# A change to a kernel

A Trainium2 kernel in Tile for eight cores. Each change is traced through the code before it is run; then its result is given, and at the end why.

## The inputs

From the reference program:

~~~python
kernel_name = 'mk_macaron_d1_jaxref_r8_2fffa6'
~~~

The reference program's inputs, by name, type and shape, before any split over the cores:

~~~text
L0_attn_hidden_states: bfloat16 [8, 256, 512]
L0_attn_Wq: bfloat16 [4096, 512]
L0_attn_Wk: bfloat16 [1024, 512]
L0_attn_Wv: bfloat16 [1024, 512]
L0_attn_Wo: bfloat16 [512, 4096]
L0_ffn_router_w: bfloat16 [512, 16]
L0_ffn_router_b: bfloat16 [16]
L0_ffn_router_bias: bfloat16 [16]
L0_ffn_ew1: bfloat16 [16, 512, 128]
L0_ffn_eb1: bfloat16 [16, 128]
L0_ffn_ew2: bfloat16 [16, 512, 128]
L0_ffn_eb2: bfloat16 [16, 128]
L0_ffn_ew3: bfloat16 [16, 128, 512]
L0_ffn_eb3: bfloat16 [16, 512]
L0_ffn_sw1: bfloat16 [512, 256]
L0_ffn_sb1: bfloat16 [256]
L0_ffn_sw2: bfloat16 [512, 256]
L0_ffn_sb2: bfloat16 [256]
L0_ffn_sw3: bfloat16 [256, 512]
L0_ffn_sb3: bfloat16 [512]
~~~

## The kernel

This version passes the check below.

~~~python
import numpy as np
import ml_dtypes
import concourse.tile as tile
import concourse.bass as bass
from concourse import mybir
from concourse.kernels.custom_comms.operand import get_peer_info
from concourse.libnrt import PhysicalAddress, logical_to_physical_core_id
BF = mybir.dt.bfloat16
F32 = mybir.dt.float32
U32 = mybir.dt.uint32
I32 = mybir.dt.int32
ACTF = mybir.ActivationFunctionType
ALU = mybir.AluOpType
AX = mybir.AxisListType
ET = mybir.EngineType
S, E, H, KV, D = 256, 512, 32, 8, 128
NE, INTER, SI = 16, 128, 256
WARM0, WARM1, WARM2, WARM3 = 40, 4, 26, 5
DM = 6
NS = 5
SCALE = 1.0 / float(np.sqrt(D))
NEG = -1e30
WHY = "an index that max_index found in a row of 16"
WHYN = "a count of 16 flags"
def input_shard_spec():
    return {"L0_attn_hidden_states": (("core_a", "core_b", "hbm"), None, None)}
def kernel(tc, ins, outs):
    nc = tc.nc
    out = outs[0]
    x_in = ins["L0_attn_hidden_states"]
    def I(k):
        h = ins["L0_ffn_" + k]
        return h[tuple(slice(None) for _ in h.shape)]
    Wq, Wk, Wv, Wo = (ins["L0_attn_W" + c] for c in "qkvo")
    inv = 1.0 / (10000.0 ** (np.arange(0, D, 2, dtype=np.float32) / D))
    ang = np.arange(S, dtype=np.float32)[None, :] * inv[:, None]
    ang = np.concatenate([ang, ang], 0)
    sgn = np.concatenate([np.ones((64, 1)), -np.ones((64, 1))], 0)
    tabs = np.stack([np.cos(ang), np.sin(ang) * sgn], 1).astype(ml_dtypes.bfloat16)
    tabs_d = nc.inline_tensor(tabs, name="rope_tabs")
    ii = np.arange(128)
    mA = np.where(ii[None, :] >= ii[:, None], 0.0, NEG)
    mB = np.where(ii[None, :] <= ii[:, None], 0.0, NEG)
    eye = np.eye(128)
    io = np.concatenate([np.tile(np.arange(16)[None], (128, 1)), np.arange(128)[:, None], np.full((128, 1), -0.5)], 1)
    cst = np.concatenate([eye, np.ones((128, 16)), 2 * eye, io, 0.5 * eye, 4 * eye], 1).astype(ml_dtypes.bfloat16)
    cst_d = nc.inline_tensor(cst, name="cst_tab")
    msk = np.concatenate([np.tile(mA, 4), np.tile(mB, 4)], 1).astype(ml_dtypes.bfloat16)
    msk_d = nc.inline_tensor(msk, name="msk_tab")
    with (
        tc.sbuf_pool(name="w", bufs=1) as W,
        tc.sbuf_pool(name="a", bufs=1) as A,
        tc.sbuf_pool(name="t", bufs=2) as T,
        tc.psum_pool(name="ps", bufs=4) as PS,
        tc.psum_pool(name="tp", bufs=2) as PT,
        tc.psum_pool(name="acc", bufs=2) as PA,
    ):
        zero = W.tile([128, 128], BF, name="zero")
        nc.vector.memset(zero[:], 0.0)
        tiny = W.tile([128, 1], F32, name="tiny")
        nc.scalar.activation(tiny[:], zero[:, 0:1], ACTF.Exp)
        x = [A.tile([128, E], BF, name=f"x{t}") for t in range(2)]
        for t in range(2):
            nc.sync.dma_start(x[t][:], x_in[0, t * 128:(t + 1) * 128, :])
        cs = W.tile([128, 546], BF, name="cs")
        nc.sync.dma_start(cs[:], cst_d[:])
        ident, ones, ident2, identh, ident4 = cs[:, 0:128], cs[:, 128:144], cs[:, 144:272], cs[:, 290:418], cs[:, 418:546]
        rw = W.tile([128, 4, NE], BF, name="rw")
        nc.sync.dma_start(rw[:], I("router_w").rearrange("(p c) e -> p c e", c=4))
        rbb = W.tile([128, 2, NE], BF, name="rbb")
        nc.sync.dma_start(rbb[:, 0, :], I("router_b")[None, :].broadcast_to([128, NE]))
        nc.sync.dma_start(rbb[:, 1, :], I("router_bias")[None, :].broadcast_to([128, NE]))
        iot = W.tile([128, 18], F32, name="iot")
        nc.gpsimd.tensor_copy(iot[:], cs[:, 272:290])
        iota, iotap = iot[:, 0:16], iot[0:16, 16:17]
        mhalf_t = W.tile([128, 1], F32, name="mhalf")
        nc.vector.memset(mhalf_t[:], -0.5)
        mhalf = mhalf_t[:]
        sb = W.tile([2, 2, 128], BF, name="sb")
        nc.gpsimd.dma_start(sb[:, 0, :], I("sb1").rearrange("(a b) -> a b", b=128))
        nc.gpsimd.dma_start(sb[:, 1, :], I("sb2").rearrange("(a b) -> a b", b=128))
        sw1 = W.tile([128, 4, SI], BF, name="sw1")
        sw2 = W.tile([128, 4, SI], BF, name="sw2")
        sw3 = W.tile([128, 2, E], BF, name="sw3")
        nc.sync.dma_start(sw1[:], I("sw1").rearrange("(p c) i -> p c i", c=4))
        nc.sync.dma_start(sw2[:], I("sw2").rearrange("(p c) i -> p c i", c=4))
        nc.sync.dma_start(sw3[:], I("sw3").rearrange("(k p) e -> p k e", p=128))
        eb = W.tile([16, 2, 128], BF, name="eb")
        nc.sync.dma_start(eb[:, 0, :], I("eb1"))
        nc.sync.dma_start(eb[:, 1, :], I("eb2"))
        b3 = W.tile([17, E], BF, name="b3")
        nc.sync.dma_start(b3[0:16, :], I("eb3"))
        nc.sync.dma_start(b3[16:17, :], I("sb3")[None, :])
        b3x2 = W.tile([17, E], BF, name="b3x2")
        msk_t = W.tile([128, 1024], BF, name="msk")
        mask = [msk_t[:, 0:512], msk_t[:, 512:1024]]
        tabs_t = W.tile([128, 2, S], BF, name="tabs")
        big = W.tile([128, 3, NE, E], BF, name="big")
        bigf = big[:].rearrange("p a b c -> p (a b c)")
        WvT = bigf[:, 0:4096].rearrange("p (c n) -> p c n", c=4)
        WkT = bigf[:, 4096:8192].rearrange("p (c n) -> p c n", c=4)
        WqT = [bigf[:, 8192 + 2048 * g:8192 + 2048 * (g + 1)].rearrange("p (c n) -> p c n", c=4) for g in range(KV)]
        WoT = W.tile([128, KV, 4, E], BF, name="WoT")
        nc.sync.dma_start_transpose(WvT, Wv[:, :])
        def load_attn_weights():
            nc.sync.dma_start_transpose(WkT, Wk[:, :])
            for g in range(KV + 4):
                if g < KV:
                    nc.sync.dma_start_transpose(WqT[g], Wq[g * 512:(g + 1) * 512, :])
                if g == 0:
                    nc.sync.dma_start(tabs_t[:], tabs_d[:])
                    nc.sync.dma_start(msk_t[:], msk_d[:])
                if g >= 4:
                    nc.sync.dma_start_transpose(WoT[:, g - 4], Wo[:, (g - 4) * 512:(g - 3) * 512])
        def psum(shape, dt, name):
            return PS.tile(shape, dt, name=name, tag="ps")
        def warm(n):
            wp = psum([128, 128], F32, "warm")
            for _ in range(n):
                nc.tensor.matmul(wp[:], lhsT=zero[:], rhs=zero[:], start=True, stop=True)
        warm(WARM0)
        sbT = W.tile([128, 4], F32, name="sbT")
        sbh = W.tile([128, 2], F32, name="sbh")
        def shared_bias():
            sb_ps = psum([128, 4], F32, "sb_ps")
            for j in range(2):
                nc.tensor.matmul(sb_ps[:, 2 * j:2 * j + 2], lhsT=sb[:, j, :], rhs=ident[0:2, 0:2], start=True, stop=True)
            nc.vector.tensor_copy(sbT[:], sb_ps[:])
            nc.vector.tensor_scalar(sbh[:], sb_ps[:, 0:2], 0.5, None, ALU.mult)
        def layernorm_steps(src, strided, dst, eps=1e-5, copy=None, on_act=False):
            st = T.tile([128, 6], F32, name="st")
            nc.vector.bn_stats(st[:], src)
            if copy is not None:
                nc.scalar.copy(copy, src)
                src = copy
            if on_act:
                yield
            mv = T.tile([128, 2], F32, name="mv")
            nc.vector.bn_aggr(mv[:], st[:])
            ve = T.tile([128, 1], F32, name="ve")
            nc.vector.tensor_scalar(ve[:], mv[:, 1:2], eps, None, ALU.add)
            yield
            rstd = T.tile([128, 1], F32, name="rstd")
            nc.gpsimd.tensor_tensor(rstd[:], ve[:], mhalf, ALU.pow)
            yield
            xn = T.tile([128, E], BF, name="xn")
            nc.vector.tensor_scalar(xn[:], src, mv[:, 0:1], rstd[:], ALU.subtract, ALU.mult)
            yield
            tp = PT.tile([128, 4, 128], BF, name="tpx", tag="tp")
            for c in range(4):
                src_c = xn[:].rearrange("p (q c) -> p c q", c=4)[:, c, :] if strided else xn[:, c * 128:(c + 1) * 128]
                nc.tensor.transpose(tp[:, c, :], src_c, ident)
            yield
            (nc.scalar.copy if on_act else nc.vector.tensor_copy)(dst, tp[:])
            yield
        class FFN:
            def __init__(self, srcs, tag, resident, copies=None, steps=False):
                self.steps = self.route(srcs, tag, resident, copies or [None] * len(srcs))
                self.hs = [[] for _ in srcs]
                self.acc = [None] * len(srcs)
                if not steps:
                    for _ in self.steps:
                        pass
            def route(self, srcs, tag, resident, copies):
                self.nt, self.tag, self.resident = nt, _, _ = len(srcs), tag, resident
                self.n = n = 128 * nt
                self.xT = A.tile([128, 4, n], BF, name="xT_" + tag)
                self.gT = A.tile([17, n], BF, name="gT_" + tag)
                lns = [layernorm_steps(srcs[t], True, self.xT[:, :, t * 128:(t + 1) * 128], copy=copies[t]) for t in range(nt)]
                for _ in range(5):
                    for ln in lns:
                        next(ln)
                    yield
                lg = psum([128, nt, NE], F32, "lg")
                for t in range(nt):
                    for c in range(4):
                        nc.tensor.matmul(lg[:, t, :], lhsT=self.xT[:, c, t * 128:(t + 1) * 128], rhs=rw[:, c, :],
                                         start=(c == 0), stop=(c == 3))
                yield "logits"
                l = T.tile([128, nt, NE], F32, name="l" + str(nt))
                nc.vector.tensor_tensor(l[:], lg[:], rbb[:, 0:1, :].broadcast_to([128, nt, NE]), ALU.add)
                nm = T.tile([128, nt], F32, name="nm" + str(nt))
                nc.vector.tensor_reduce(nm[:], l[:], axis=AX.X, op=ALU.max, negate=True)
                yield "maxed"
                ex = T.tile([128, nt, NE], F32, name="ex" + str(nt))
                sm = T.tile([128, nt], F32, name="sm" + str(nt))
                for t in range(nt):
                    nc.scalar.activation(ex[:, t, :], l[:, t, :], ACTF.Exp, bias=nm[:, t:t + 1], accum_out=sm[:, t:t + 1])
                yield
                rs = T.tile([128, nt], F32, name="rs" + str(nt))
                nc.vector.reciprocal(rs[:], sm[:])
                sc = T.tile([128, nt, NE], F32, name="sc" + str(nt))
                m8 = T.tile([128, nt, 8], F32, name="m8" + str(nt))
                i8 = T.tile([128, nt, 8], U32, name="i8" + str(nt))
                for t in range(nt):
                    nc.vector.scalar_tensor_tensor(sc[:, t, :], ex[:, t, :], rs[:, t:t + 1], rbb[:, 1, :], ALU.mult, ALU.add)
                for t in range(nt):
                    nc.vector.max(m8[:, t, :], sc[:, t, :])
                for t in range(nt):
                    nc.vector.max_index(i8[:, t, :], m8[:, t, :], sc[:, t, :])
                oh = T.tile([128, nt, 2, NE], BF, name="oh" + str(nt))
                nc.vector.tensor_tensor(oh[:], iota[:, None, None, :].broadcast_to([128, nt, 2, NE]),
                                        i8[:, :, 0:2, None].broadcast_to([128, nt, 2, NE]), ALU.is_equal)
                nz = T.tile([128, nt, NE], BF, name="nz" + str(nt))
                nc.vector.tensor_tensor(nz[:], oh[:, :, 0, :], oh[:, :, 1, :], ALU.add)
                yield
                cn = psum([16, NE], F32, "cn")
                for t in range(nt):
                    nc.tensor.matmul(cn[:], lhsT=ones, rhs=nz[:, t, :], start=(t == 0), stop=(t == nt - 1))
                gab = T.tile([128, nt, 2, NE], F32, name="gab" + str(nt))
                nc.vector.tensor_tensor(gab[:], oh[:], m8[:, :, 0:2, None].broadcast_to([128, nt, 2, NE]), ALU.mult)
                gate = T.tile([128, nt, 17], BF, name="gate" + str(nt))
                nc.gpsimd.memset(gate[:, :, 16:17], 1.0)
                nc.vector.tensor_tensor(gate[:, :, 0:16], gab[:, :, 0, :], gab[:, :, 1, :], ALU.add)
                yield "counted"
                key = T.tile([16, NE], F32, name="key")
                nc.vector.scalar_tensor_tensor(key[:], cn[:], 32.0, iota[0:16, :], ALU.mult, ALU.add)
                self.ixlo = A.tile([16, 8], U32, name="ixlo_" + tag)
                self.idx = idx = A.tile([16, 16], U32, name="idx_" + tag)
                k8 = T.tile([16, 8], F32, name="k8")
                nc.vector.max(k8[:], key[:])
                nc.vector.max_index(self.ixlo[:], k8[:], key[:])
                self.regs = {}
                key2 = T.tile([16, NE], F32, name="key2")
                nc.vector.match_replace(key2[:], k8[:], key[:], -1.0)
                self.nf = T.tile([16, NE], F32, name="nf")
                nact = T.tile([16, 1], F32, name="nact")
                nc.vector.tensor_scalar(self.nf[:], key[:], 31.5, 0.0, ALU.is_gt, ALU.add, accum_out=nact[:])
                k8b = T.tile([16, 8], F32, name="k8b")
                nc.vector.max(k8b[:], key2[:])
                self.ni = A.tile([16, 1], I32, name="ni_" + tag)
                nc.vector.tensor_copy(self.ni[:], nact[:])
                nc.vector.max_index(idx[:, 8:16], k8b[:], key2[:])
                nc.vector.tensor_copy(idx[:, 0:8], self.ixlo[:])
                self.P = A.tile([16, 16], BF, name="P_" + tag)
                nc.vector.tensor_scalar(self.P[:], idx[:], iotap, None, ALU.is_equal)
                yield "ranked"
                gps = PT.tile([17, n], BF, name="gps", tag="tp")
                for t in range(nt):
                    nc.tensor.transpose(gps[:, t * 128:(t + 1) * 128], gate[:, t, :], ident)
                self.G = A.tile([128, NE, n], BF, name="G_" + tag, tag={"f1": "qT", "f20": "G", "f21": "kT"}[tag])
                yield
                bps = psum([128, 2, 16], F32, "bps")
                for j in range(2):
                    nc.tensor.matmul(bps[:, j, :], lhsT=eb[:, j, :], rhs=self.P[:], start=True, stop=True)
                nc.vector.tensor_copy(self.gT[:], gps[:])
                yield
                self.bT = A.tile([128, 2, 16], F32, name="bT_" + tag)
                nc.vector.tensor_copy(self.bT[:], bps[:])
                self.bh = A.tile([128, 16], F32, name="bh_" + tag)
                nc.vector.tensor_scalar(self.bh[:], bps[:, 0, :], 0.5, None, ALU.mult)
                self.w = {}
            def load_regs(self, s0, n):
                _, vals = nc.values_load_multi_w_load_instructions(
                    (self.ixlo if s0 + n <= 8 else self.idx)[0:1, s0:s0 + n], engines=[ET.PE] if self.resident else [ET.SP], min_val=0,
                    max_val=NE - 1, skip_runtime_bounds_check_because=WHY)
                for j, v in enumerate(vals):
                    self.regs[s0 + j] = v
                    if self.resident:
                        self.w[s0 + j] = [big[:, k, bass.ds(v, 1), :].rearrange("p o i -> p (o i)") for k in range(3)]
            def load(self, s, e=None):
                e = self.regs[s] if e is None else e
                w = W.tile([128, 3, E], BF, name=f"slot{s}_{self.tag}", tag=f"sl{s}")
                for j, nm in enumerate(("ew1", "ew2")):
                    nc.sync.dma_start(w[:, j, :].rearrange("p (c i) -> p c i", c=4),
                                  I(nm)[bass.ds(e, 1)].rearrange("o (p c) i -> p (o c) i", c=4))
                self.last_load = nc.sync.dma_start(w[:, 2, :], I("ew3")[bass.ds(e, 1)].rearrange("o p e -> p (o e)"))
                self.w[s] = [w[:, k, :] for k in range(3)]
            def gates(self, s0, ns):
                n = self.n
                per = 512 // n
                for s in range(s0, s0 + ns, per):
                    per = min(per, s0 + ns - s)
                    gp = psum([128, per, n], F32, "gp")
                    for j in range(per):
                        nc.tensor.matmul(gp[:, j, :], lhsT=self.P[:, s + j:s + j + 1].broadcast_to([16, 128]),
                                         rhs=self.gT[0:16, :], start=True, stop=True)
                    nc.scalar.copy(self.G[:, s:s + per, :], gp[:])
            def hidden(self, ts, w1, w2, bh, b1, b2, w3, g, spread=False):
                lo, n = ts[0] * 128, 128 * len(ts)
                hp = psum([128, 2, n], F32, "hp")
                for j, w in enumerate((w1, w2)):
                    for c in range(4):
                        nc.tensor.matmul(hp[:, j, :], lhsT=w(c), rhs=self.xT[:, c, lo:lo + n],
                                         start=(c == 0), stop=(c == 3))
                if not self.resident:
                    s1 = T.tile([128, n], BF, name="s1", bufs=2)
                    nc.scalar.activation(s1[:], hp[:, 0, :], ACTF.Silu, bias=b1)
                    return ts, hp, s1, None, b2, w3, g
                za = T.tile([128, n], F32, name="za", bufs=3)
                nc.scalar.activation(za[:], hp[:, 0, :], ACTF.Identity, bias=b1)
                if g is not None:
                    gz = T.tile([128, n], F32, name="gz", bufs=3)
                    nc.gpsimd.tensor_tensor(gz[:], za[:], g, ALU.mult)
                    za = gz
                th = T.tile([128, n], F32, name="th", bufs=3)
                nc.scalar.activation(th[:], hp[:, 0, :], ACTF.Tanh, bias=bh, scale=0.5)
                if spread:
                    hb = T.tile([128, n], F32, name="hb", bufs=2)
                    nc.scalar.activation(hb[:], hp[:, 1, :], ACTF.Identity, bias=b2)
                    u = T.tile([128, n], F32, name="zz", bufs=2)
                    nc.gpsimd.tensor_tensor(u[:], za[:], hb[:], ALU.mult)
                    return ts, None, u, th, b2, w3, None
                return ts, hp, za, th, b2, w3, None
            def hidden_fin(self, unit):
                ts, hp, ag, th, b2, w3, g = unit
                n = 128 * len(ts)
                if th is not None and hp is None:
                    u = ag
                elif th is not None:
                    u = T.tile([128, n], F32, name="zz", bufs=2)
                    nc.vector.scalar_tensor_tensor(u[:], hp[:, 1, :], b2, ag[:], ALU.add, ALU.mult)
                hh = T.tile([128, n], BF, name="hh", tag="hh" if g is not None else "hhs", bufs=4)
                if th is not None:
                    nc.vector.scalar_tensor_tensor(hh[:], th[:], 1.0, u[:], ALU.add, ALU.mult)
                else:
                    nc.vector.scalar_tensor_tensor(hh[:], hp[:, 1, :], b2, ag[:], ALU.add, ALU.mult)
                if g is not None:
                    hg = T.tile([128, n], BF, name="hg", bufs=5)
                    nc.vector.tensor_tensor(hg[:], hh[:], g, ALU.mult)
                    hh = hg
                for j, t in enumerate(ts):
                    self.hs[t].append((hh[:, j * 128:(j + 1) * 128], w3))
            def down(self, t, stop=False):
                for k, (hh, w3) in enumerate(self.hs[t]):
                    nc.tensor.matmul(self.acc[t][:], lhsT=hh, rhs=w3, start=False,
                                     stop=stop and k == len(self.hs[t]) - 1)
                self.hs[t] = []
            def shared(self, ts, k):
                for t in ts:
                    if self.acc[t] is None:
                        self.acc[t] = PA.tile([128, E], F32, name="facc", tag="acc")
                return self.hidden(ts, lambda c: sw1[:, c, k * 128:(k + 1) * 128], lambda c: sw2[:, c, k * 128:(k + 1) * 128],
                                   sbh[:, k:k + 1], sbT[:, k:k + 1], sbT[:, 2 + k:3 + k], sw3[:, k, :], None)
            def slot(self, ts, s, spread=False):
                w = self.w[s]
                return self.hidden(ts, lambda c: w[0][:, c * 128:(c + 1) * 128], lambda c: w[1][:, c * 128:(c + 1) * 128],
                                   self.bh[:, s:s + 1], self.bT[:, 0, s:s + 1], self.bT[:, 1, s:s + 1], w[2],
                                   self.G[:, s, ts[0] * 128:(ts[-1] + 1) * 128], spread)
            def any_slot(self, i):
                Ps = T.tile([16, 1], BF, name="Ps")
                nc.vector.tensor_copy(Ps[:], self.P[:, bass.ds(i, 1)])
                bs = T.tile([128, 3], F32, name="bs")
                for j in range(2):
                    nc.vector.tensor_copy(bs[:, j:j + 1], self.bT[:, j, bass.ds(i, 1)])
                nc.vector.tensor_copy(bs[:, 2:3], self.bh[:, bass.ds(i, 1)])
                ix = T.tile([1, 1], U32, name="ix")
                nc.vector.tensor_copy(ix[:], self.idx[0:1, bass.ds(i, 1)])
                e = nc.values_load(ix[0:1, 0:1], engines=[ET.PE] if self.resident else [ET.SP], min_val=0,
                                   max_val=NE - 1, skip_runtime_bounds_check_because=WHY)
                if self.resident:
                    w = [big[:, k, bass.ds(e, 1), :].rearrange("p o i -> p (o i)") for k in range(3)]
                else:
                    self.load("x", e)
                    w = self.w["x"]
                n = self.n
                gp = psum([128, n], F32, "gp")
                nc.tensor.matmul(gp[:], lhsT=Ps[:].broadcast_to([16, 128]), rhs=self.gT[0:16, :], start=True, stop=True)
                g = T.tile([128, n], BF, name="g1")
                nc.scalar.copy(g[:], gp[:])
                ts = list(range(self.nt))
                self.hidden_fin(self.hidden(
                    ts, lambda c: w[0][:, c * 128:(c + 1) * 128], lambda c: w[1][:, c * 128:(c + 1) * 128],
                    bs[:, 2:3], bs[:, 0:1], bs[:, 1:2], w[2], g[:]))
                for t in ts:
                    self.down(t)
            def bias3(self, t, stop=False):
                nc.tensor.matmul(self.acc[t][:], lhsT=self.gT[:, t * 128:(t + 1) * 128], rhs=(b3x2 if self.resident else b3)[:],
                                 start=False, stop=stop)
        x2 = [A.tile([128, E], BF, name=f"x2_{t}") for t in range(2)]
        def rest(fs, ni):
            n_act = nc.values_load(ni[0:1, 0:1], min_val=0, max_val=NE, skip_runtime_bounds_check_because=WHYN)
            with tc.If(n_act > NS):
                for f in fs:
                    held, f.hs = f.hs, [[] for _ in f.hs]
                    if f.resident:
                        f.load_regs(NS, 2)
                    f.gates(NS, 2)
                    for s in range(NS, NS + 2):
                        f.hidden_fin(f.slot(list(range(f.nt)), s))
                        for t in range(f.nt):
                            f.down(t)
                    f.hs = held
                with tc.If(n_act > NS + 2):
                    with tc.For_i(NS + 2, n_act, 1) as i:
                        for f in fs:
                            held, f.hs = f.hs, [[] for _ in f.hs]
                            f.any_slot(i)
                            f.hs = held
        f1 = FFN([x[0][:], x[1][:]], "f1", False, steps=True)
        def f1_route():
            for k, mark in enumerate(f1.steps):
                if k == 2:
                    shared_bias()
                if mark == "logits":
                    sh0 = f1.shared([0, 1], 0)
                    warm(14)
                if mark == "counted":
                    sh1 = f1.shared([0, 1], 1)
                    warm(4)
                if mark == "ranked":
                    f1.hidden_fin(sh0)
            f1.hidden_fin(sh1)
            for t in range(2):
                nc.tensor.matmul(f1.acc[t][:], lhsT=ident2, rhs=x[t][:], start=True, stop=False)
        with tc.manual_schedule(engines={ET.PE, ET.DVE}):
            f1_route()
        f1.load_regs(0, NS + 2)
        for s in range(NS + 2):
            f1.load(s)
        with tc.issue_after(f1.last_load.ins):
            load_attn_weights()
        rest([f1], f1.ni)
        xaT = A.tile([128, 4, S], BF, name="xaT")
        with tc.manual_schedule(engines={ET.PE, ET.DVE}):
            f1.gates(0, NS)
            for t in range(2):
                f1.down(t)
                f1.bias3(t)
            units = []
            for s in range(NS):
                if s < 1:
                    warm(WARM1)
                units.append(f1.slot([0, 1], s))
                if s > 0:
                    for t in range(2):
                        f1.down(t)
                    f1.hidden_fin(units[s - 1])
            for t in range(2):
                f1.down(t)
            f1.hidden_fin(units[-1])
            warm(8)
            for t in range(2):
                f1.down(t, stop=True)
            ln0, ln1 = (layernorm_steps(f1.acc[t][:], False, xaT[:, :, t * 128:(t + 1) * 128], 4e-5, x2[t][:], True)
                        for t in range(2))
            next(ln0)
            next(ln0)
            next(ln0)
            next(ln1)
            next(ln0)
            next(ln1)
            next(ln1)
            warm(WARM2)
            next(ln0)
            next(ln0)
            next(ln1)
            next(ln1)
            next(ln1)
        v = A.tile([128, 2, KV * D], BF, name="v")
        def v_proj(t, n):
            pv = psum([128, 512], F32, "pv")
            for c in range(4):
                nc.tensor.matmul(pv[:], lhsT=xaT[:, c, t * 128:(t + 1) * 128], rhs=WvT[:, c, n * 512:(n + 1) * 512],
                                 start=(c == 0), stop=(c == 3))
            nc.scalar.copy(v[:, t, n * 512:(n + 1) * 512], pv[:])
            yield
        cosb = tabs_t[:, 0:1, :].broadcast_to([128, 2, S])
        sinb = tabs_t[:, 1:2, :].broadcast_to([128, 2, S])
        def proj_rope(w, dst, scale, split=1, add_eng=nc.gpsimd):
            pq = psum([128, 2, S], F32, "pq")
            n = S if split == 1 else 128
            for t in range(split):
                for j in range(2):
                    for c in range(4):
                        nc.tensor.matmul(pq[:, j, t * n:(t + 1) * n], lhsT=w[:, c, j * 128:(j + 1) * 128],
                                         rhs=xaT[:, c, t * n:(t + 1) * n], start=(c == 0), stop=(c == 3))
            raw = T.tile([128, 2, S], BF, name="raw", bufs=5)
            nc.scalar.activation(raw[:], pq[:], ACTF.Copy, scale=scale)
            yield
            qc = T.tile([128, 2, S], BF, name="qc", bufs=3)
            nc.vector.tensor_tensor(qc[:], raw[:], cosb, ALU.mult)
            qs = T.tile([128, 2, S], BF, name="qs", bufs=3)
            nc.vector.tensor_tensor(qs[0:64], raw[64:128], sinb[64:128], ALU.mult)
            nc.vector.tensor_tensor(qs[64:128], raw[0:64], sinb[0:64], ALU.mult)
            add_eng.tensor_tensor(dst, qc[:], qs[:], ALU.add)
        kT = A.tile([128, KV, S], BF, name="kT")
        qT = A.tile([128, H, S], BF, name="qT")
        oacc = {}
        x3 = [A.tile([128, E], BF, name=f"x3_{t}") for t in range(2)]
        def k_proj(j, **kw):
            return proj_rope(WkT[:, :, j * 256:(j + 1) * 256], kT[:, 2 * j:2 * j + 2, :], 1.0, 2, **kw)
        def q_proj(g, j, **kw):
            return proj_rope(WqT[g][:, :, j * 256:(j + 1) * 256], qT[:, g * 4 + 2 * j:g * 4 + 2 * j + 2, :], SCALE, **kw)
        def all_of(*gens):
            for gen in gens:
                for _ in gen:
                    pass
        seq = [(g, 0) for g in range(KV)] + [(g, 1) for g in range(KV)]
        N = len(seq)
        sps, nms, prs, pns, pts, ats = {}, {}, {}, {}, {}, {}
        v_at = {0: (1, 0), 1: (1, 1), 3: (0, 0), 4: (0, 1)}
        def scores(i):
            g, b = seq[i]
            qs_, ks_ = b * 128, (1 - b) * 128
            sps[i] = sp = psum([128, 4, 128], F32, "sp")
            if i < DM:
                nc.tensor.matmul(sp[:].rearrange("p h q -> p (h q)"), lhsT=ident, rhs=mask[b], start=True, stop=True)
            for h in range(4):
                nc.tensor.matmul(sp[:, h, :], lhsT=qT[:, g * 4 + h, qs_:qs_ + 128], rhs=kT[:, g, ks_:ks_ + 128],
                                 start=i >= DM, stop=True, skip_group_check=True)
        def rowmax(i):
            nms[i] = nmx = T.tile([128, 4], F32, name="nmx", bufs=4)
            if i < DM:
                nc.vector.tensor_reduce(nmx[:], sps[i][:], axis=AX.X, op=ALU.max, negate=True)
            else:
                for h in range(4):
                    nc.vector.tensor_tensor_reduce(sps[i][:, h, :], sps[i][:, h, :], mask[seq[i][1]][:, 0:128], -1.0, 3e38,
                                                   ALU.add, ALU.min, nmx[:, h:h + 1])
        def expo(i):
            sp = sps.pop(i)
            nmx = nms.pop(i)
            p = T.tile([128, 4, 128], BF, name="p", bufs=3)
            sums = T.tile([128, 4], F32, name="sums", bufs=4)
            for h in range(4):
                nc.scalar.activation(p[:, h, :], sp[:, h, :], ACTF.Exp, bias=nmx[:, h:h + 1], scale=1.0 if i < DM else -1.0,
                                     accum_out=sums[:, h:h + 1])
            prs[i] = p, sums
        def norm(i):
            p, sums = prs.pop(i)
            rec = T.tile([128, 4], F32, name="rec", bufs=4)
            nc.vector.reciprocal(rec[:], sums[:])
            pns[i] = pn = T.tile([128, 4, 128], BF, name="pn", bufs=3)
            for h in (2, 3, 0, 1):
                (nc.gpsimd if i >= KV and h >= 2 else nc.vector).tensor_scalar(pn[:, h, :], p[:, h, :], rec[:, h:h + 1], None, ALU.mult)
        def transp(i):
            pn = pns.pop(i)
            pT_ps = PT.tile([128, 4, 128], BF, name="pT_ps", tag="tp")
            for h in (0, 1, 2, 3):
                nc.tensor.transpose(pT_ps[:, h, :], pn[:, h, :], ident)
            pts[i] = pT = T.tile([128, 512], BF, name="pT", bufs=3)
            nc.scalar.copy(pT[:], pT_ps[:].rearrange("p h q -> p (h q)"))
        def av(i):
            g, b = seq[i]
            ps = PT.tile([128, 4, 128], F32, name="av", tag="tp")
            nc.tensor.matmul(ps[:].rearrange("p h q -> p (h q)"), lhsT=v[:, 1 - b, g * 128:(g + 1) * 128], rhs=pts.pop(i)[:],
                             start=True, stop=True)
            ats[i] = aT = T.tile([128, 4, 128], BF, name="aT", bufs=4)
            if i < 3:
                nc.scalar.copy(aT[:], ps[:])
            else:
                nc.vector.tensor_copy(aT[:], ps[:])
        def wo(i):
            g, b = seq[i]
            aT = ats.pop(i)
            if g == 0:
                oacc[b] = PA.tile([128, E], F32, name="oacc", tag="acc")
                nc.tensor.matmul(oacc[b][:], lhsT=identh, rhs=x2[b][:], start=True, stop=False)
            for h in range(4):
                nc.tensor.matmul(oacc[b][:], lhsT=aT[:, h, :], rhs=WoT[:, g, h, :],
                                 start=False, stop=(g == KV - 1 and h == 3))
        def experts(k):
            nm = ("ew1", "ew2", "ew3")[k]
            for e0 in range(0, NE, 4):
                if k < 2:
                    nc.sync.dma_start(big[:, k, e0:e0 + 4, :].rearrange("p e (c i) -> p e c i", c=4),
                                      I(nm)[e0:e0 + 4].rearrange("e (p c) i -> p e c i", c=4))
                else:
                    nc.sync.dma_start(big[:, k, e0:e0 + 4, :], I(nm)[e0:e0 + 4].rearrange("e p n -> p e n"))
        all_of(k_proj(0, add_eng=nc.vector), q_proj(0, 0, add_eng=nc.vector), q_proj(0, 1), k_proj(1), q_proj(1, 0), q_proj(1, 1),
               k_proj(2), q_proj(2, 0), q_proj(2, 1), k_proj(3))
        f2 = []
        old = []
        units = []
        route_at = {(KV + 5, 1), (KV + 5, 2), (KV + 6, 0), (KV + 6, 2), (KV + 7, 0), (KV + 7, 1), (KV + 7, 2),
                    (KV + 8, 0), (KV + 8, 1), (KV + 9, 1), (KV + 9, 2), (KV + 10, 0), (KV + 10, 1)}
        def route_step(i, j):
            if (i, j) == (KV + 5, 1):
                f2.append(FFN([oacc[0][:]], "f20", True, [x3[0][:]], steps=True))
            if (i, j) in route_at:
                next(f2[0].steps, None)
        def unit(k):
            units.append(f2[0].shared([0], k) if k < 2 else f2[0].slot([0], k - 2, True))
        def fin(k):
            f2[0].hidden_fin(units[k])
        def ffn_jobs(i):
            f20 = f2[0]
            if i == N + 2:
                wo(N - 2)
                all_of(f20.steps)
                f20.load_regs(0, NS)
                f20.gates(0, NS)
                unit(0)
                wo(N - 1)
        with tc.manual_schedule(engines={ET.PE, ET.Activation, ET.DVE, ET.Pool}):
            for i in range(N + 3):
                gens = []
                if i in v_at:
                    gens.append(v_proj(*v_at[i]))
                if i + 3 < KV:
                    gens += [q_proj(i + 3, 0), q_proj(i + 3, 1)]
                if i < N:
                    scores(i)
                    rowmax(i)
                    expo(i)
                if 0 <= i - 1 < N:
                    norm(i - 1)
                all_of(*old)
                for gen in gens[:1]:
                    next(gen)
                route_step(i, 0)
                if 0 <= i - 5 < N:
                    wo(i - 5)
                if 0 <= i - 2 < N:
                    transp(i - 2)
                route_step(i, 1)
                for gen in gens[1:]:
                    next(gen)
                old = gens
                if 0 <= i - 3 < N:
                    av(i - 3)
                route_step(i, 2)
                if i == KV:
                    nc.vector.tensor_scalar(b3x2[:], b3[:], 2.0, None, ALU.mult)
                if i > N:
                    ffn_jobs(i)
                if i in (2, 5, 7):
                    experts({2: 1, 5: 0, 7: 2}[i])
            f20, f21 = f2[0], FFN([oacc[1][:]], "f21", True, [x3[1][:]], steps=True)
            f2.append(f21)
            def chain():
                next(f21.steps, None)
            chain()
            chain()
            nc.tensor.matmul(f20.acc[0][:], lhsT=ident4, rhs=x3[0][:], start=True, stop=False)
            unit(1)
            fin(0)
            unit(2)
            chain()
            chain()
            fin(1)
            unit(3)
            chain()
            f20.down(0)
            chain()
            fin(2)
            unit(4)
            chain()
            chain()
            fin(3)
            f20.down(0)
            unit(5)
            chain()
            v0 = f21.shared([0], 0)
            nc.tensor.matmul(f21.acc[0][:], lhsT=ident4, rhs=x3[1][:], start=True, stop=False)
            chain()
            fin(4)
            f20.down(0)
            warm(WARM3)
            chain()
            chain()
            fin(5)
            f21.hidden_fin(v0)
            chain()
            chain()
            f20.down(0)
            f21.down(0)
            warm(WARM3)
            f21.load_regs(0, NS)
        mine = [A.tile([128, E], BF, name=f"mine{t}") for t in range(2)]
        every = [WoT[:, 2 * t:2 * t + 2].rearrange("p g h e -> p (g h) e") for t in range(2)]
        nimax = A.tile([16, 1], I32, name="nimax")
        nc.vector.tensor_tensor(nimax[:], f2[0].ni[:], f2[1].ni[:], ALU.max)
        rest(f2, nimax)
        with tc.collective(replica_groups=[list(range(8))], shared_outs=every, sems=4) as cc:
            def routes(arm):
                rank = arm.logical % 8
                pas = [PhysicalAddress.from_phys(logical_to_physical_core_id(arm.logical - rank + r, arm.node_id_4),
                                                 node_id=arm.node_id_4) for r in range(8)]
                return rank, [get_peer_info(pa, pas[0]) for pa in pas]
            def send(t):
                for arm in tc.SwitchCoreId([ET.Pool]):
                    rank, peers = routes(arm)
                    if rank:
                        to = peers[rank]
                        cc.remote_dma(every[t][:, rank], mine[t][:], remote_sem=cc.sems[2 * t + rank // 4], pid=to.peer_pid,
                                      routing_id=to.peer_routing_id, dma_engine_mask=to.peer_dma_mask)
                    elif t == 0:
                        cc.wait_entry_barrier(synchronizes=[every[0]])
            def store():
                for arm in tc.SwitchCoreId([ET.Pool, ET.SP]):
                    rank, peers = routes(arm)
                    if rank == 0:
                        for t in range(2):
                            nc.sync.dma_start(out[0, t * 128:(t + 1) * 128, :], mine[t][:])
                            for k, (a, b) in enumerate(((1, 4), (4, 8))):
                                cc.wait_inc(cc.sems[2 * t + k], sum(bin(p.peer_dma_mask).count("1") for p in peers[a:b]),
                                            acquire=[every[t][:, a:b]])
                                nc.sync.dma_start(out[a:b, t * 128:(t + 1) * 128, :].rearrange("r p e -> p r e"),
                                                  every[t][:, a:b])
            with tc.manual_schedule(engines={ET.PE, ET.Activation, ET.DVE}):
                f21.bias3(0)
                unit(6)
                units2 = [f21.shared([0], 1)]
                f21.gates(0, NS)
                fin(6)
                for s in range(NS):
                    units2.append(f21.slot([0], s))
                    if s == 0:
                        f20.down(0)
                        f20.bias3(0, True)
                        nc.scalar.activation(mine[0][:], f20.acc[0][:], ACTF.Copy, scale=0.25)
                        send(0)
                    f21.down(0)
                    f21.hidden_fin(units2[s])
                f21.down(0)
                f21.hidden_fin(units2[-1])
                f21.down(0, stop=True)
                nc.scalar.activation(mine[1][:], f21.acc[0][:], ACTF.Copy, scale=0.25)
            send(1)
            store()
~~~

## The check

Each version is built for the chip and then run in the instruction-level simulator with its race detector on. The run must end, and the outputs must be finite and agree with the reference within bounds. A version can fail by a data race, a semaphore race, a deadlock, NaN or inf, wrong values, a read of memory that it has not written, or a refusal by the build. The simulator fills memory that was never written with NaN and refuses most reads of bytes that still belong to an earlier tile. Tile gives a tile its slot at its first write; tiles of one tag take their slots in the order in which the code first writes them, while other ready work may be reordered; a deadlock over slots is found when the kernel is built.

## Change 1, to the kernel above

~~~diff
--- before.py
+++ after.py
@@ -15,8 +15,7 @@
 ET = mybir.EngineType
 S, E, H, KV, D = 256, 512, 32, 8, 128
 NE, INTER, SI = 16, 128, 256
-WARM0, WARM1, WARM2, WARM3 = 40, 4, 26, 5
-DM = 6
+WARM0, WARM1, WARM2, WARM3 = 40, 4, 26, 8
 NS = 5
 SCALE = 1.0 / float(np.sqrt(D))
 NEG = -1e30
@@ -133,8 +132,7 @@
             if copy is not None:
                 nc.scalar.copy(copy, src)
                 src = copy
-            if on_act:
-                yield
+            yield
             mv = T.tile([128, 2], F32, name="mv")
             nc.vector.bn_aggr(mv[:], st[:])
             ve = T.tile([128, 1], F32, name="ve")
@@ -146,7 +144,7 @@
             xn = T.tile([128, E], BF, name="xn")
             nc.vector.tensor_scalar(xn[:], src, mv[:, 0:1], rstd[:], ALU.subtract, ALU.mult)
             yield
-            tp = PT.tile([128, 4, 128], BF, name="tpx", tag="tp")
+            tp = psum([128, 4, 128], BF, "tpx")
             for c in range(4):
                 src_c = xn[:].rearrange("p (q c) -> p c q", c=4)[:, c, :] if strided else xn[:, c * 128:(c + 1) * 128]
                 nc.tensor.transpose(tp[:, c, :], src_c, ident)
@@ -157,6 +155,7 @@
             def __init__(self, srcs, tag, resident, copies=None, steps=False):
                 self.steps = self.route(srcs, tag, resident, copies or [None] * len(srcs))
                 self.hs = [[] for _ in srcs]
+                self.inner = False
                 self.acc = [None] * len(srcs)
                 if not steps:
                     for _ in self.steps:
@@ -167,7 +166,7 @@
                 self.xT = A.tile([128, 4, n], BF, name="xT_" + tag)
                 self.gT = A.tile([17, n], BF, name="gT_" + tag)
                 lns = [layernorm_steps(srcs[t], True, self.xT[:, :, t * 128:(t + 1) * 128], copy=copies[t]) for t in range(nt)]
-                for _ in range(5):
+                for _ in range(6):
                     for ln in lns:
                         next(ln)
                     yield
@@ -210,7 +209,7 @@
                 gab = T.tile([128, nt, 2, NE], F32, name="gab" + str(nt))
                 nc.vector.tensor_tensor(gab[:], oh[:], m8[:, :, 0:2, None].broadcast_to([128, nt, 2, NE]), ALU.mult)
                 gate = T.tile([128, nt, 17], BF, name="gate" + str(nt))
-                nc.gpsimd.memset(gate[:, :, 16:17], 1.0)
+                nc.vector.memset(gate[:, :, 16:17], 1.0)
                 nc.vector.tensor_tensor(gate[:, :, 0:16], gab[:, :, 0, :], gab[:, :, 1, :], ALU.add)
                 yield "counted"
                 key = T.tile([16, NE], F32, name="key")
@@ -235,7 +234,7 @@
                 self.P = A.tile([16, 16], BF, name="P_" + tag)
                 nc.vector.tensor_scalar(self.P[:], idx[:], iotap, None, ALU.is_equal)
                 yield "ranked"
-                gps = PT.tile([17, n], BF, name="gps", tag="tp")
+                gps = psum([17, n], BF, "gps")
                 for t in range(nt):
                     nc.tensor.transpose(gps[:, t * 128:(t + 1) * 128], gate[:, t, :], ident)
                 self.G = A.tile([128, NE, n], BF, name="G_" + tag, tag={"f1": "qT", "f20": "G", "f21": "kT"}[tag])
@@ -276,7 +275,7 @@
                         nc.tensor.matmul(gp[:, j, :], lhsT=self.P[:, s + j:s + j + 1].broadcast_to([16, 128]),
                                          rhs=self.gT[0:16, :], start=True, stop=True)
                     nc.scalar.copy(self.G[:, s:s + per, :], gp[:])
-            def hidden(self, ts, w1, w2, bh, b1, b2, w3, g, spread=False):
+            def hidden(self, ts, w1, w2, bh, b1, b2, w3, g, spread=None):
                 lo, n = ts[0] * 128, 128 * len(ts)
                 hp = psum([128, 2, n], F32, "hp")
                 for j, w in enumerate((w1, w2)):
@@ -289,13 +288,20 @@
                     return ts, hp, s1, None, b2, w3, g
                 za = T.tile([128, n], F32, name="za", bufs=3)
                 nc.scalar.activation(za[:], hp[:, 0, :], ACTF.Identity, bias=b1)
-                if g is not None:
+                if spread == "dve":
+                    u1 = T.tile([128, n], F32, name="zz", bufs=2)
+                    nc.vector.scalar_tensor_tensor(u1[:], hp[:, 1, :], b2, g, ALU.add, ALU.mult)
+                    u = T.tile([128, n], F32, name="hb", bufs=2)
+                    nc.vector.tensor_tensor(u[:], u1[:], za[:], ALU.mult)
+                elif g is not None:
                     gz = T.tile([128, n], F32, name="gz", bufs=3)
                     nc.gpsimd.tensor_tensor(gz[:], za[:], g, ALU.mult)
                     za = gz
                 th = T.tile([128, n], F32, name="th", bufs=3)
                 nc.scalar.activation(th[:], hp[:, 0, :], ACTF.Tanh, bias=bh, scale=0.5)
-                if spread:
+                if spread == "dve":
+                    return ts, None, u, th, b2, w3, None
+                if spread == "pool":
                     hb = T.tile([128, n], F32, name="hb", bufs=2)
                     nc.scalar.activation(hb[:], hp[:, 1, :], ACTF.Identity, bias=b2)
                     u = T.tile([128, n], F32, name="zz", bufs=2)
@@ -310,7 +316,7 @@
                 elif th is not None:
                     u = T.tile([128, n], F32, name="zz", bufs=2)
                     nc.vector.scalar_tensor_tensor(u[:], hp[:, 1, :], b2, ag[:], ALU.add, ALU.mult)
-                hh = T.tile([128, n], BF, name="hh", tag="hh" if g is not None else "hhs", bufs=4)
+                hh = T.tile([128, n], BF, name="hh", tag="hh" if g is not None or self.inner else "hhs", bufs=4)
                 if th is not None:
                     nc.vector.scalar_tensor_tensor(hh[:], th[:], 1.0, u[:], ALU.add, ALU.mult)
                 else:
@@ -332,7 +338,7 @@
                         self.acc[t] = PA.tile([128, E], F32, name="facc", tag="acc")
                 return self.hidden(ts, lambda c: sw1[:, c, k * 128:(k + 1) * 128], lambda c: sw2[:, c, k * 128:(k + 1) * 128],
                                    sbh[:, k:k + 1], sbT[:, k:k + 1], sbT[:, 2 + k:3 + k], sw3[:, k, :], None)
-            def slot(self, ts, s, spread=False):
+            def slot(self, ts, s, spread=None):
                 w = self.w[s]
                 return self.hidden(ts, lambda c: w[0][:, c * 128:(c + 1) * 128], lambda c: w[1][:, c * 128:(c + 1) * 128],
                                    self.bh[:, s:s + 1], self.bT[:, 0, s:s + 1], self.bT[:, 1, s:s + 1], w[2],
@@ -372,7 +378,7 @@
             n_act = nc.values_load(ni[0:1, 0:1], min_val=0, max_val=NE, skip_runtime_bounds_check_because=WHYN)
             with tc.If(n_act > NS):
                 for f in fs:
-                    held, f.hs = f.hs, [[] for _ in f.hs]
+                    held, f.hs, f.inner = f.hs, [[] for _ in f.hs], True
                     if f.resident:
                         f.load_regs(NS, 2)
                     f.gates(NS, 2)
@@ -380,17 +386,17 @@
                         f.hidden_fin(f.slot(list(range(f.nt)), s))
                         for t in range(f.nt):
                             f.down(t)
-                    f.hs = held
+                    f.hs, f.inner = held, False
                 with tc.If(n_act > NS + 2):
                     with tc.For_i(NS + 2, n_act, 1) as i:
                         for f in fs:
-                            held, f.hs = f.hs, [[] for _ in f.hs]
+                            held, f.hs, f.inner = f.hs, [[] for _ in f.hs], True
                             f.any_slot(i)
-                            f.hs = held
+                            f.hs, f.inner = held, False
         f1 = FFN([x[0][:], x[1][:]], "f1", False, steps=True)
         def f1_route():
             for k, mark in enumerate(f1.steps):
-                if k == 2:
+                if k == 3:
                     shared_bias()
                 if mark == "logits":
                     sh0 = f1.shared([0, 1], 0)
@@ -414,6 +420,7 @@
         xaT = A.tile([128, 4, S], BF, name="xaT")
         with tc.manual_schedule(engines={ET.PE, ET.DVE}):
             f1.gates(0, NS)
+            warm(6)
             for t in range(2):
                 f1.down(t)
                 f1.bias3(t)
@@ -494,26 +501,20 @@
             g, b = seq[i]
             qs_, ks_ = b * 128, (1 - b) * 128
             sps[i] = sp = psum([128, 4, 128], F32, "sp")
-            if i < DM:
-                nc.tensor.matmul(sp[:].rearrange("p h q -> p (h q)"), lhsT=ident, rhs=mask[b], start=True, stop=True)
+            nc.tensor.matmul(sp[:].rearrange("p h q -> p (h q)"), lhsT=ident, rhs=mask[b], start=True, stop=True)
             for h in range(4):
                 nc.tensor.matmul(sp[:, h, :], lhsT=qT[:, g * 4 + h, qs_:qs_ + 128], rhs=kT[:, g, ks_:ks_ + 128],
-                                 start=i >= DM, stop=True, skip_group_check=True)
+                                 start=False, stop=True, skip_group_check=True)
         def rowmax(i):
             nms[i] = nmx = T.tile([128, 4], F32, name="nmx", bufs=4)
-            if i < DM:
-                nc.vector.tensor_reduce(nmx[:], sps[i][:], axis=AX.X, op=ALU.max, negate=True)
-            else:
-                for h in range(4):
-                    nc.vector.tensor_tensor_reduce(sps[i][:, h, :], sps[i][:, h, :], mask[seq[i][1]][:, 0:128], -1.0, 3e38,
-                                                   ALU.add, ALU.min, nmx[:, h:h + 1])
+            nc.vector.tensor_reduce(nmx[:], sps[i][:], axis=AX.X, op=ALU.max, negate=True)
         def expo(i):
             sp = sps.pop(i)
             nmx = nms.pop(i)
             p = T.tile([128, 4, 128], BF, name="p", bufs=3)
             sums = T.tile([128, 4], F32, name="sums", bufs=4)
             for h in range(4):
-                nc.scalar.activation(p[:, h, :], sp[:, h, :], ACTF.Exp, bias=nmx[:, h:h + 1], scale=1.0 if i < DM else -1.0,
+                nc.scalar.activation(p[:, h, :], sp[:, h, :], ACTF.Exp, bias=nmx[:, h:h + 1],
                                      accum_out=sums[:, h:h + 1])
             prs[i] = p, sums
         def norm(i):
@@ -522,7 +523,7 @@
             nc.vector.reciprocal(rec[:], sums[:])
             pns[i] = pn = T.tile([128, 4, 128], BF, name="pn", bufs=3)
             for h in (2, 3, 0, 1):
-                (nc.gpsimd if i >= KV and h >= 2 else nc.vector).tensor_scalar(pn[:, h, :], p[:, h, :], rec[:, h:h + 1], None, ALU.mult)
+                (nc.gpsimd if KV <= i < N - 2 and h >= 2 else nc.vector).tensor_scalar(pn[:, h, :], p[:, h, :], rec[:, h:h + 1], None, ALU.mult)
         def transp(i):
             pn = pns.pop(i)
             pT_ps = PT.tile([128, 4, 128], BF, name="pT_ps", tag="tp")
@@ -562,15 +563,15 @@
         f2 = []
         old = []
         units = []
-        route_at = {(KV + 5, 1), (KV + 5, 2), (KV + 6, 0), (KV + 6, 2), (KV + 7, 0), (KV + 7, 1), (KV + 7, 2),
-                    (KV + 8, 0), (KV + 8, 1), (KV + 9, 1), (KV + 9, 2), (KV + 10, 0), (KV + 10, 1)}
+        route_at = {(KV + 4, 1), (KV + 5, 0), (KV + 5, 1), (KV + 6, 0), (KV + 6, 2), (KV + 7, 0), (KV + 7, 2),
+                    (KV + 8, 0), (KV + 8, 1), (KV + 8, 2), (KV + 9, 2), (KV + 10, 0), (KV + 10, 1)}
         def route_step(i, j):
-            if (i, j) == (KV + 5, 1):
+            if (i, j) == (KV + 4, 1):
                 f2.append(FFN([oacc[0][:]], "f20", True, [x3[0][:]], steps=True))
             if (i, j) in route_at:
                 next(f2[0].steps, None)
         def unit(k):
-            units.append(f2[0].shared([0], k) if k < 2 else f2[0].slot([0], k - 2, True))
+            units.append(f2[0].shared([0], k) if k < 2 else f2[0].slot([0], k - 2, "pool"))
         def fin(k):
             f2[0].hidden_fin(units[k])
         def ffn_jobs(i):
@@ -622,6 +623,7 @@
                 next(f21.steps, None)
             chain()
             chain()
+            chain()
             nc.tensor.matmul(f20.acc[0][:], lhsT=ident4, rhs=x3[0][:], start=True, stop=False)
             unit(1)
             fin(0)
@@ -631,31 +633,31 @@
             fin(1)
             unit(3)
             chain()
+            chain()
             f20.down(0)
-            chain()
             fin(2)
+            chain()
+            chain()
             unit(4)
-            chain()
-            chain()
             fin(3)
             f20.down(0)
+            chain()
             unit(5)
-            chain()
+            f20.down(0)
             v0 = f21.shared([0], 0)
             nc.tensor.matmul(f21.acc[0][:], lhsT=ident4, rhs=x3[1][:], start=True, stop=False)
             chain()
             fin(4)
+            warm(WARM3)
+            chain()
+            chain()
+            warm(WARM3)
+            chain()
+            chain()
             f20.down(0)
             warm(WARM3)
-            chain()
-            chain()
             fin(5)
             f21.hidden_fin(v0)
-            chain()
-            chain()
-            f20.down(0)
-            f21.down(0)
-            warm(WARM3)
             f21.load_regs(0, NS)
         mine = [A.tile([128, E], BF, name=f"mine{t}") for t in range(2)]
         every = [WoT[:, 2 * t:2 * t + 2].rearrange("p g h e -> p (g h) e") for t in range(2)]
@@ -695,14 +697,17 @@
                 f21.gates(0, NS)
                 fin(6)
                 for s in range(NS):
-                    units2.append(f21.slot([0], s))
+                    if s == NS - 1:
+                        f21.hidden_fin(units2[s])
+                    units2.append(f21.slot([0], s, "dve" if s == NS - 1 else None))
                     if s == 0:
                         f20.down(0)
                         f20.bias3(0, True)
                         nc.scalar.activation(mine[0][:], f20.acc[0][:], ACTF.Copy, scale=0.25)
                         send(0)
-                    f21.down(0)
-                    f21.hidden_fin(units2[s])
+                    if s < NS - 1:
+                        f21.down(0)
+                        f21.hidden_fin(units2[s])
                 f21.down(0)
                 f21.hidden_fin(units2[-1])
                 f21.down(0, stop=True)
~~~

### Trace

1. The hunks in order.
 - `WARM3` goes 5 to 8 and `DM` goes away.
 - `layernorm_steps` always yields after `bn_stats`; its `tpx` moves from pool `tp` (2 banks) to tag `ps` (4 banks).
 - `FFN.inner` is new; the LN loop runs 6 rounds; the `gate` memset moves to VectorE; `gps` moves to `ps`.
 - `hidden` takes `spread` as None, "pool" or "dve"; the "dve" path uses tags `zz` and `hb`.
 - `hh` uses tag "hh" when `inner`; `rest` sets and clears `inner`.
 - `shared_bias` runs at k==3; `warm(6)` is added.
 - `scores`, `rowmax` and `expo` keep only the mask-by-matmul form; `norm` uses GpSimd only for 8 <= i < 14.
 - `route_at` starts at (12,1); the `chain` sequence is reordered; the last loop treats s == 4 apart.

2. Does the generator still deliver everything? `layernorm_steps` now yields after stats, `ve`, `rstd`, `xn`, transposes and copy: six. `for _ in range(6)` reaches the copy without exhausting it. For `xaT`, ln0 is called 3+1+2 = 6 times and ln1 1+2+3 = 6 times, so neither raises StopIteration and both copies are emitted.

3. The f20 schedule. `route` has 14 yields: 6 LN, logits, maxed, one after `ex`, one after `nz`, counted, ranked, one after `gps`, one after `gT`. The 13 entries of `route_at` take 13 of them, ending at (18,1) with `gps`. `all_of(f20.steps)` at i = N+2 = 18 runs the rest, including `bT` and `bh`, before `load_regs`, `gates` and `unit(0)`.

4. Is `oacc[0]` complete at (12,1), one iteration earlier than before? At i=12 `wo(i - 5)` is `wo(7)`, with g = 7, b = 0 and `stop` at h == 3. It stands before `route_step(i, 1)`. `bn_stats` therefore follows the final matmul in code, and Tile supplies the wait. `oacc[1]` is first written by `wo(8)` at i=13, into the other `acc` slot.

5. The f21 count. Chains are 3, then 2 after `unit(2)`, 2 after `unit(3)`, 2 after `fin(2)`, 1 before `unit(5)`, 1 before `fin(4)`, 2 and 2 around the warms: 15. Fourteen yields plus the tail need 15, so `self.w = {}` runs before `f21.load_regs`, which then fills it. `ni` comes at chain 12, before `nimax`.

6. Can tag `ps`, 4 slots, deadlock now that `tpx` and `gps` share it?
 - f1: `sb_ps` is read at once; two `tpx` are read in the next round. Later the live set is `hp` of sh0, `hp` of sh1, `cn`, and a warm tile that no instruction reads. `key` reads `cn` and `hidden_fin(sh0)` frees its `hp` before `gps` is written; then sh1, `gps` and `bps` make three.
 - Main loop: `tpx` from (14,2) to (15,0) spans `sp(15)` only, whose readers are in the same trip. `lg` spans (15,2) to (16,0).
 - After the loop: `hp` of unit 1 with `tpx` at chain 5; `lg` from chain 7 to 8; then v0's `hp` with `cn`, or with `gps`, `bps` and a spent warm. "pool" units finish with `hp` inside `hidden`.
 No allocation needs a reader that comes later in program order.

7. Tags in the reordered chain. `zz` has 2 buffers: u of unit 2 plus the temporary of `fin(1)` is 2; units 2 and 3 make 2; `fin(2)` precedes `unit(4)`, giving 3 and 4; `fin(3)` precedes `unit(5)`, giving 4 and 5. `th` has 3: units 4, 5 and v0 is exactly 3, and `fin(4)` then frees one. `fin(5)` frees a `zz` before `hidden_fin(v0)` takes one.

8. Now `fin(5)` and v0 stay in `hs` across `rest`, because the downs that followed them are gone. Could the If body need their slots? Slots there have g returned as None, which would choose "hhs", but `self.inner` is True, so they use "hh". Each is consumed by `f.down(t)` directly. After `rest`, `f.hs` is restored. `hhs` then holds `fin(5)`, v0 and `fin(6)`: 3 of 4. At s=0 `f20.down(0)` consumes two and `f21.down(0)` consumes v0. Nothing is lost, and `f20.bias3(0, True)` still comes last on f20's accumulator.

9. The f20 downs otherwise: the first takes units 0 and 1, the next units 2 and 3, the one after `unit(5)` finds an empty list and emits nothing, the next takes unit 4. The `ident4` matmul with `start=True` precedes all of them. For f21, its `ident4` matmul follows v0 and precedes `bias3` and the If, so later matmuls without start have a cleared and written base. The Trainium skill's PSUM page makes that first flag decisive.

10. The last loop. At s=0..3, `units2[s]` is finished after `f21.down`. At s=4, `hidden_fin(units2[4])` comes first, then slot 4 becomes `units2[5]`. The down after the loop takes units 3 and 4; `units2[-1]` is finished and taken with `stop`. Six units, each once.

11. The "dve" formula: `u1 = (hp1 + b2) * g`, `u = u1 * za`, and `hidden_fin` sees `hp` None and uses `ag`. This is the same product as (hp1+b2)·(za·g), with `th + 1` applied later. `scalar_tensor_tensor` has one PSUM tensor, `hp`, while g is SBUF; the PSUM page allows one. `za` is written by ScalarE before it is read. Tags `zz` and `hb` keep fp32 [128,128], and no other holder is live.

12. Scores: the mask matmul starts the whole 512-column bank, and four matmuls add with `start=False`. No clear comes between. The reduction gives a negated max and Exp has scale 1. This is the i < 6 form for all 16; `mask[b]` has [128,512] and is loaded. No use of `DM` remains in the printed lines.

13. Small items. VectorE may memset `gate`, a bf16 SBUF column disjoint from 0:16. `sbT` is written at k==3, before the logits mark at k==6. `tpx` is 1 KiB and `gps` at most 512 bytes per partition, each within a bank; the pools still total 4+2+2 = 8 banks. `f20.acc` takes the slot of `oacc[0]`, whose two readers ran at step one.

14. Weighing: every count closes. The riskiest new access is the pair of `hhs` tiles held across the If bodies, closed by the `self.inner` choice of tag "hh". No fault emerges, so a pass is forecast, with the residual risk in slot scheduling.

Verdict before the run: it passes the check (chance of passing: 89 in 100).

### Result

The version passed the check.

## Why change 1 passed

A near version deadlocked:

~~~text
concourse.bass_interp.DeadlockException: Deadlock detected!
Tile hh_2105 (needed by I-2078, BassTileConditionalBlock from kernel.py::378) is waiting for a slot of tag 'hhs' of pool 't' (bufs=4); only 2 of that tag's slots are held (by hh_2049, hh_2053), but this control-flow block can't start until as many are free as its body uses.
If the tiles on a line above must be live at the same time, raise bufs= for their tag or give some of them another tag.
Core 0, ins I-2265, InstMatmult from kernel.py::373 deadlocked waiting for instruction I-2176, InstMatmult from kernel.py::331 to start in instruction I-2265
[cut]
~~~

From that version to this one:

~~~diff
--- before.py
+++ after.py
@@ -156,4 +156,5 @@
                 self.steps = self.route(srcs, tag, resident, copies or [None] * len(srcs))
                 self.hs = [[] for _ in srcs]
+                self.inner = False
                 self.acc = [None] * len(srcs)
                 if not steps:
@@ -316,5 +317,5 @@
                     u = T.tile([128, n], F32, name="zz", bufs=2)
                     nc.vector.scalar_tensor_tensor(u[:], hp[:, 1, :], b2, ag[:], ALU.add, ALU.mult)
-                hh = T.tile([128, n], BF, name="hh", tag="hh" if g is not None else "hhs", bufs=4)
+                hh = T.tile([128, n], BF, name="hh", tag="hh" if g is not None or self.inner else "hhs", bufs=4)
                 if th is not None:
                     nc.vector.scalar_tensor_tensor(hh[:], th[:], 1.0, u[:], ALU.add, ALU.mult)
@@ -378,5 +379,5 @@
             with tc.If(n_act > NS):
                 for f in fs:
-                    held, f.hs = f.hs, [[] for _ in f.hs]
+                    held, f.hs, f.inner = f.hs, [[] for _ in f.hs], True
                     if f.resident:
                         f.load_regs(NS, 2)
@@ -386,11 +387,11 @@
                         for t in range(f.nt):
                             f.down(t)
-                    f.hs = held
+                    f.hs, f.inner = held, False
                 with tc.If(n_act > NS + 2):
                     with tc.For_i(NS + 2, n_act, 1) as i:
                         for f in fs:
-                            held, f.hs = f.hs, [[] for _ in f.hs]
+                            held, f.hs, f.inner = f.hs, [[] for _ in f.hs], True
                             f.any_slot(i)
-                            f.hs = held
+                            f.hs, f.inner = held, False
         f1 = FFN([x[0][:], x[1][:]], "f1", False, steps=True)
         def f1_route():
~~~

The riskiest place is `rest(f2, nimax)`. The change moves downs away, so `fin(5)` and `f21.hidden_fin(v0)` each leave an `hh` tile in `hs`. Their readers, `f20.down(0)` and `f21.down(0)`, come only after the If, in the s == 0 trip. In the kernel before the change, both downs followed `hidden_fin(v0)` and preceded `rest`, so no `hhs` tile was held there.

The rule comes from the message: this control-flow block cannot start until as many slots of tag "hhs" are free as its body uses. Resident `hidden` returns `None` for g, so without `self.inner` the body's tiles take tag "hhs" (bufs=4). The body makes two per FFN for `NS` and `NS + 1`, four in all, plus those of `any_slot`. The message says two slots are held by `hh_2049` and `hh_2053` (likely the tiles of `fin(5)` and `v0`), leaving two free. The block waits for the downs, and the downs come after the block.

`tag="hh" if g is not None or self.inner else "hhs"` sends the body's tiles to "hh", where nothing is held at that point: f1's tiles of that tag were consumed long before. `f.inner` is set in both bodies and cleared after each, so later tiles return to "hhs".

The trace in hindsight. The forecast was right, and step 8 decided it: it asks whether the If body could need the slots of the two tiles held across `rest`, and closes that with `self.inner`. It did not state the rule that a block waits for all its body's slots at once; the near version's message supplies that.

The 14 yields, 13 `route_at` entries, 15 chains, six layer-norm calls for each of ln0 and ln1, and 3 of 4 `hhs` slots after `fin(6)` all hold. The pass settles the residual doubt of step 14 about slot scheduling in the build and simulator; a chip run is not run.

To carry over. When a change moves the last reader of a tile past a Tile If or loop, count the slots of that tag held across the block against all the slots the block's body uses, and check which tag the body's tiles really take.
